# A change to a kernel

A Trainium2 kernel in raw Bass. Each change is traced through the code before it is run; then its result is given, and at the end why.

## The inputs

From the reference program:

~~~python
kernel_name = 'mk_prb_d1_jaxref_r8_ddfff2'
_drawn_inputs = setup_inputs
def setup_inputs(seed: int=0):
    np.random.seed(seed)
    _w = jnp.asarray
    def _L0_attn_setup():
        import jax, jax.numpy as jnp
        import numpy as np
        D_MODEL = 128
        N_HEADS = 16
        HEAD_DIM = D_MODEL // N_HEADS
        ROPE_BASE = 10000.0
        def _rope(q, k):
            S, Dh = (q.shape[1], q.shape[-1])
            inv_freq = 1.0 / ROPE_BASE ** (jnp.arange(0, Dh, 2, dtype=jnp.float32) / Dh)
            t = jnp.arange(S, dtype=jnp.float32)
            freqs = jnp.outer(t, inv_freq)
            emb = jnp.concatenate([freqs, freqs], axis=-1)
            cos = jnp.cos(emb)[None, :, None, :]
            sin = jnp.sin(emb)[None, :, None, :]
            def rotate_half(v):
                v1, v2 = (v[..., :Dh // 2], v[..., Dh // 2:])
                return jnp.concatenate([-v2, v1], axis=-1)
            return (q * cos + rotate_half(q) * sin, k * cos + rotate_half(k) * sin)
        key = jax.random.key(seed)
        ks = jax.random.split(key, 5)
        B, S = (1, 512)
        scale = 1.0 / np.sqrt(D_MODEL)
        x = jax.random.normal(ks[0], (B, S, D_MODEL), dtype=jnp.float32)
        Wq = jax.random.normal(ks[1], (D_MODEL, D_MODEL), dtype=jnp.float32) * scale
        Wk = jax.random.normal(ks[2], (D_MODEL, D_MODEL), dtype=jnp.float32) * scale
        Wv = jax.random.normal(ks[3], (D_MODEL, D_MODEL), dtype=jnp.float32) * scale
        Wo = jax.random.normal(ks[4], (D_MODEL, D_MODEL), dtype=jnp.float32) * scale
        return {'x': x, 'Wq': Wq, 'Wk': Wk, 'Wv': Wv, 'Wo': Wo}
    _L0_attn_in = _L0_attn_setup()
    def _L0_ffn_setup():
        import jax, jax.numpy as jnp
        import numpy as np
        B, N, C, F, E, K = (2, 256, 128, 512, 8, 2)
        key = jax.random.key(seed)
        k = jax.random.split(key, 6)
        xavier1 = float(np.sqrt(6.0 / (C + F)))
        xavier2 = float(np.sqrt(6.0 / (F + C)))
        return {'x': jax.random.normal(k[0], (B, N, C), dtype=jnp.float32), 'router_w': jax.random.normal(k[1], (E, C), dtype=jnp.float32) * 0.01, 'w1': jax.random.uniform(k[2], (E, F, C), dtype=jnp.float32, minval=-xavier1, maxval=xavier1), 'b1': jnp.zeros((E, F), dtype=jnp.float32), 'w2': jax.random.uniform(k[3], (E, C, F), dtype=jnp.float32, minval=-xavier2, maxval=xavier2), 'b2': jnp.zeros((E, C), dtype=jnp.float32)}
    _L0_ffn_in = _L0_ffn_setup()
    _d = {'L0_attn_x': _L0_attn_in['x'], 'L0_attn_Wq': _L0_attn_in['Wq'], 'L0_attn_Wk': _L0_attn_in['Wk'], 'L0_attn_Wv': _L0_attn_in['Wv'], 'L0_attn_Wo': _L0_attn_in['Wo'], 'L0_ffn_router_w': _L0_ffn_in['router_w'], 'L0_ffn_w1': _L0_ffn_in['w1'], 'L0_ffn_b1': _L0_ffn_in['b1'], 'L0_ffn_w2': _L0_ffn_in['w2'], 'L0_ffn_b2': _L0_ffn_in['b2']}
    _x0 = _d['L0_attn_x']
    _d['L0_attn_x'] = jax.random.normal(jax.random.fold_in(jax.random.key(seed), 1), (4, 1024, 128), dtype=_x0.dtype)
    del _x0
    return _d
def setup_inputs(seed=0):
    import zlib
    import numpy as np
    out = dict(_drawn_inputs(seed))
    spreads = {'L0_ffn_b1': (0.0, 0.1), 'L0_ffn_b2': (0.0, 0.1)}
    factors = {}
    for name, (base, spread) in spreads.items():
        noise = np.random.default_rng([zlib.crc32(name.encode()), seed]).standard_normal(out[name].shape)
        drawn = base * np.exp(spread * noise) if base else spread * noise
        out[name] = jnp.asarray(drawn.astype(out[name].dtype))
    for name, factor in factors.items():
        out[name] = (out[name] * factor).astype(out[name].dtype)
    return out
~~~

## The kernel

This version passes the check below. Parts that the changes do not touch are left out, as marked.

~~~python
from contextlib import ExitStack
import concourse.bass as bass
from concourse import mybir
F32 = mybir.dt.float32
BF16 = mybir.dt.bfloat16
ACT = mybir.ActivationFunctionType
ALU = mybir.AluOpType
AX_X = mybir.AxisListType.X
P = 128
B, S, C = 4, 1024, 128
T = S // P
NT = B * T
H, DH = 16, 8
HG = 4
G = H // HG
UNITS = B * G
E, F = 8, 512
FC = F // P
HALF = 512
PARTS = 3
KROWS = PARTS * PARTS * DH
KALL = KROWS + 2
SCALE = DH ** -0.5
BIG = 1e30
EPS = 1e-5
class Steps:
    def __init__(self, eng, sem, base=0):
        self.eng, self.sem, self.base, self.n = eng, sem, base, 0
    def done(self, ins):
        ins.then_inc(self.sem, 1)
        self.n += 1
    def settle(self):
        self.eng.wait_ge(self.sem, self.base + self.n)
def past(n):
    return not (isinstance(n, int) and n == 0)
def max_items():
    items = [(0, [0, 1, 2, 3], P), (1, [0, 1, 2, 3], 2 * P)]
    items += [(qb, hs, HALF) for qb in (2, 3) for hs in ([0, 1], [2, 3])]
    items += [(qb, [h], 2 * HALF) for qb in range(4, T) for h in range(HG)]
    return items
def attention_steps():
    return [(c, kb, max(0, kb - 4 * c) * P) for c in range(2) for kb in range(4 * c + 4)]
def block_program(nc, x, wq, wqs, wk, wks, wv, wo, router, w1, b1, w2, b2, cos_t, sin_t, consts, out,
                  parts_d, heads_d):
    ctx = ExitStack()
    with ctx:
        def sb(name, shape, dt=F32):
            return ctx.enter_context(nc.sbuf_tensor(name, shape, dt))
        def psum(name, shape):
            return ctx.enter_context(nc.psum_tensor(name, shape, F32))
        def sem(name):
            return ctx.enter_context(nc.semaphore(name))
        ITEMS, STEPS = max_items(), attention_steps()
        NI, NS = len(ITEMS), len(STEPS)
        MI = NI + 1
        W_END = 8
# ... lines 57 to 60 left out
        xnT = sb("xnT", [P, S])
        xnT_all = sb("xnT_all", [P, B * S])
        tq = sb("tq", [P, S])
        tk = sb("tk", [P, S])
        qr = sb("qr", [P, S])
        kr = sb("kr", [P, S])
        qsplit = sb("qsplit", [P, PARTS, S], BF16)
        ksplit = sb("ksplit", [P, PARTS, S], BF16)
        cos_s = sb("cos_s", [P, S])
        sin_s = sb("sin_s", [P, S])
# ... lines 71 to 73 left out
        v_all = sb("v_all", [P, UNITS, T, HG * DH])
        logits = sb("logits", [P, NT, E])
        r_a = sb("r_a", [P, NT, E])
        r_b = sb("r_b", [P, NT, E])
        one1 = sb("one1", [P, NT, E])
        one2 = sb("one2", [P, NT, E])
        gates = sb("gates", [P, NT, E])
        r_s = sb("r_s", [P, 4, NT])
# ... lines 82 to 87 left out
        qstk = [sb(f"qstk{i}", [KALL, HG, S], BF16) for i in range(2)]
        kstk = [sb(f"kstk{i}", [KALL, HG, S], BF16) for i in range(2)]
        probs = [sb(f"probs{i}", [P, HG, HALF]) for i in range(3)]
        vst = [sb(f"vst{i}", [P, T, HG, 32]) for i in range(2)]
        oraw = [sb(f"oraw{i}", [P, HALF]) for i in range(2)]
        mx = [sb(f"mx{i}", [P, HG, T]) for i in range(2)]
        mneg = [sb(f"mneg{i}", [P, P], BF16) for i in range(2)]
        mrow = [sb(f"mrow{i}", [2 * HG * T, P], BF16) for i in range(2)]
        w1_s = [sb(f"w1_s{i}", [P, F]) for i in range(2)]
        w2_s = [sb(f"w2_s{i}", [P, FC, C]) for i in range(2)]
        b1_s = sb("b1_s", [P, E, FC])
        hid = sb("hid", [P, FC, HALF])
        b2_blk = sb("b2_blk", [P, NT // 2, C])
        gT = sb("gT", [P, 2, P])
        bank = ctx.enter_context(nc.psum_tensor("bank", [P, 8, HALF], F32))
        pair = [bank[:, 2 * i:2 * i + 2, :].rearrange("p a b -> p (a b)") for i in range(4)]
        st = [bank[:, i, :] for i in range(3)]
        pv = bank[:, 3, :]
        ms = [pair[2], pair[3]]
# ... lines 107 to 115 left out
        mrow_stored = [sem(f"mrow_stored{i}") for i in range(2)]
        stack_loaded = [sem(f"stack_loaded{i}") for i in range(2)]
# ... lines 118 to 121 left out
        LN = 3
        def st_of(n):
            return st[n % 3]
        def item_slots(j):
            lo, hi = j * NI // W_END, (j + 1) * NI // W_END
            return range(lo, hi) if j < W_END else ()
        @block.sync
        def _(sp):
# ... lines 130 to 134 left out
            for tab, src in ((cos_s, cos_t), (sin_s, sin_t)):
                for h in range(H):
                    sp.dma_start(tab[h * DH:(h + 1) * DH, :], src).then_inc(s["tab_loaded"], 16)
            sp.wait_ge(s["x_loaded"], 16)
            for b in range(1, B):
                sp.dma_start(x_all[:, b * T:(b + 1) * T, :],
                             x[b * S:(b + 1) * S, :].rearrange("(t p) c -> p t c", p=P)).then_inc(s["x_loaded"], 16)
                sp.wait_ge(s["x_loaded"], 16 * (b + 1))
            sp.dma_start(b1_s[:], b1).then_inc(s["ffn_b_loaded"], 16)
            sp.wait_ge(s["ones_ready"], 1)
            for t in range(NT // 2):
                sp.dma_start(b2_blk[t * E:(t + 1) * E, t, :], b2).then_inc(s["ffn_b_loaded"], 16)
            def sequence(b):
                for n, (ready, tile) in enumerate(((s["q_split"], qsplit), (s["k_split"], ksplit))):
                    sp.wait_ge(ready, b + 1)
                    sp.dma_start(parts_d[n, :, bass.ds(b * G, G), :, :].rearrange("a g r s -> (g r) a s"),
                                 tile[:]).then_inc(s["scratch_written"], 16)
# ... lines 152 to 155 left out
            def load_stacks(u, par):
                for a in range(PARTS):
                    for r in range(PARTS):
                        at = (a * PARTS + r) * DH
                        for n, stk, part in ((0, qstk[par], a), (1, kstk[par], r)):
                            src = parts_d[n, part, bass.ds(u, 1), :, :]
                            sp.dma_start(stk[at:at + DH, :, :], src.rearrange("o (h d) s -> (o d) h s", d=DH)
                                         ).then_inc(stack_loaded[par], 16)
            def store_max_rows(u, par):
                sp.wait_ge(s["scores_read"], (u + 1) * MI)
                for n in range(2):
                    sp.dma_start(qstk[par][KROWS + n:KROWS + n + 1, :, :].rearrange("o h (t q) -> o (h t) q", q=P),
                                 mrow[par][n * HG * T:(n + 1) * HG * T, :]).then_inc(mrow_stored[par], 16)
            def store_heads(u, c):
                sp.wait_ge(s["heads_copied"], 2 * u + c + 1)
                for h in range(HG):
                    sp.dma_start(heads_d[bass.ds(u, 1), h, :, c * HALF:(c + 1) * HALF].rearrange("u r q -> (u r) q"),
                                 oraw[c][32 * h:32 * h + DH + 1, :]).then_inc(heads_stored[c], 16)
            def unit(i, j, last=False):
                u = 2 * i + j
                nxt = (1 - j)
                if not last:
                    if past(u):
                        sp.wait_ge(s["scoresT_made"], u * (NS * HG))
                    load_stacks(u + 1, nxt)
                store_heads(u, 0)
                if not last:
                    store_max_rows(u + 1, nxt)
                store_heads(u, 1)
            def load_expert(e):
                sp.dma_start(w1_s[e % 2][:], w1[e]).then_inc(w1_loaded[e % 2], 16)
                sp.dma_start(w2_s[e % 2][:], w2[e]).then_inc(w1_loaded[e % 2], 16)
            load_expert(0)
            load_expert(1)
            load_stacks(0, 0)
            store_max_rows(0, 0)
            unit(0, 0)
            unit(0, 1)
            with sp.Fori(1, UNITS // 2 - 1) as i:
                unit(i, 0)
                unit(i, 1)
            unit(UNITS // 2 - 1, 0)
            unit(UNITS // 2 - 1, 1, last=True)
# ... lines 199 to 224 left out
        def _(pool):
            k = Steps(pool, s["pool_step"])
            for i in range(2):
                k.done(pool.memset(kstk[i][64:KALL, :, :], 1.0))
                k.settle()
            k.done(pool.memset(b2_blk[:], 0.0))
            k.settle()
            pool.sem_inc(s["ones_ready"], 1)
# ... lines 233 to 247 left out
            def sequence(b):
                pool.wait_ge(s["xnT_ready"], b + 1)
                pool.tensor_copy(xnT_all[:, bass.ds(b * S, S)], xnT[:]).then_inc(s["xnT_kept"], 1)
            sequence(0)
            with pool.Fori(1, B) as b:
                sequence(b)
            def stage_v(u, par):
                pool.tensor_copy(vst[par][:, :, :, 0:DH],
                                 v_all[:, bass.ds(u, 1), :, :].rearrange("p o t (h d) -> p (o t) h d", d=DH)
                                 ).then_inc(s["v_staged"], 1)
            def unit(u, par, first, last):
                if not last:
                    if not first:
                        pool.wait_ge(s["probs_used"], u * NS)
                    stage_v(u + 1, 1 - par)
                for n, (c, kb, q0) in enumerate(STEPS):
                    if kb >= 4 * c:
                        pool.wait_ge(s["probs_made"], (u * NS + n + 1) * HG)
                        pool.sem_inc(s["diag_seen"], 1)
                        t = probs[n % 3][:, :, q0:q0 + P]
                        pool.affine_select(out=t, in_=t, compare_op=ALU.is_ge, fill=0.0, base=0,
                                           pattern=[[0, HG], [1, P]], channel_multiplier=-1
                                           ).then_inc(s["diag_masked"], 1)
            pool.wait_ge(s["v_copied"], B)
            stage_v(0, 0)
            unit(0, 0, True, False)
            unit(1, 1, False, False)
            with pool.Fori(1, UNITS // 2 - 1) as i:
                unit(2 * i, 0, False, False)
                unit(2 * i + 1, 1, False, False)
            unit(UNITS - 2, 0, False, False)
            unit(UNITS - 1, 1, False, True)
        @block.scalar
        def _(act):
            act.wait_ge(s["consts_ready"], 1)
            def sequence(b):
                act.wait_ge(s["ln_centered"], b + 1)
                nc.scalar.activation(sq[:], xc[:], ACT.Square).then_inc(s["ln_squared"], 1)
                act.wait_ge(s["ln_varsum"], b + 1)
                nc.scalar.activation(stat[:, 2, :], stat[:, 1, :], ACT.Sqrt, bias=eps_s[:], scale=1.0 / C
                                     ).then_inc(s["ln_std"], 1)
# ... lines 289 to 310 left out
            with act.Fori(1, B) as b:
                sequence(b)
            act.wait_ge(s["rt_shifted"], 1)
            nc.scalar.activation(r_b[:], r_a[:], ACT.Exp).then_inc(s["rt_exped"], 1)
            def unit(u, lead):
                for n, (c, kb, q0) in enumerate(STEPS):
                    if n >= 3 or not lead:
                        act.wait_ge(s["probs_used"], u * NS + n - 2)
                    for h in range(HG):
                        at = n * HG + h
                        act.wait_ge(s["scoresT_made"], u * (NS * HG) + at + 1)
                        nc.scalar.activation(probs[n % 3][:, h, q0:HALF], st_of(at)[:, 0:HALF - q0], ACT.Exp,
                                             scale=SCALE).then_inc(s["probs_made"], 1)
# ... lines 324 to 329 left out
                def chunk(i, e=e):
                    n = e * (NT // 4) + i
                    if past(n):
                        act.wait_ge(s["y_made"], n)
                    for f in range(FC):
                        act.wait_ge(s["hid_made"], n * FC + f + 1)
                        nc.scalar.activation(hid[:, f, :], bank[:, f, :], ACT.Relu, bias=b1_s[:, e, f:f + 1]
                                             ).then_inc(s["hid_ready"], 1)
# ... lines 338 to 342 left out
        def _(dve):
# ... lines 344 to 393 left out
            k = Steps(dve, s["rt_step"])
            def wide(col):
                return r_s[:, col, :].unsqueeze(2).broadcast_to([P, NT, E])
            em = em8.unsqueeze(1).broadcast_to([P, NT, E])
            dve.wait_ge(s["logits_copied"], B)
            k.done(v.reduce_max(r_s[:, 0, :], logits[:], AX_X))
            k.settle()
            v.tensor_tensor(r_a[:], logits[:], wide(0), ALU.subtract).then_inc(s["rt_shifted"], 1)
            dve.wait_ge(s["rt_exped"], 1)
            k.done(v.reduce_sum(r_s[:, 1, :], r_b[:], AX_X))
            k.settle()
# ... lines 405 to 407 left out
            for col, one in ((2, one1), (3, one2)):
# ... lines 409 to 411 left out
                k.done(v.tensor_tensor(r_a[:], r_b[:], wide(col), ALU.is_equal))
                k.settle()
                k.done(v.tensor_tensor(r_a[:], r_a[:], em, ALU.mult))
                k.settle()
                k.done(v.tensor_reduce(r_s[:, 1, :], r_a[:], AX_X, ALU.min))
# ... lines 417 to 429 left out
            k.done(v.tensor_tensor(gates[:], one1[:], wide(2), ALU.mult))
            k.done(v.tensor_tensor(r_b[:], one2[:], wide(3), ALU.mult))
            k.settle()
            v.tensor_tensor(gates[:], gates[:], r_b[:], ALU.add).then_inc(s["gates_ready"], 1)
            dve.wait_ge(s["consts_ready"], 1)
            def read_item(u, par, n):
                qb, hs, step = ITEMS[n]
                w = (qb + 1) * P
                at = ms[(par * MI + n) % 2]
                dve.wait_ge(s["scores_made"], u * MI + n + 1)
                src = at[:, 0:w] if len(hs) == 1 else at[:, 0:len(hs) * step].rearrange(
                    "p (h w) -> p h w", w=step)[:, :, 0:w]
                v.reduce_max(mx[par][:, hs[0]:hs[-1] + 1, qb], src, AX_X).then_inc(s["scores_read"], 1)
            def split_max(u, par):
                dve.wait_ge(s["scores_read"], u * MI + NI)
                m = mx[par][:].rearrange("p h t -> p (h t)")
                w = HG * T
                v.tensor_scalar(mneg[par][:, 0:w], m, -1.0, None, ALU.mult).then_inc(s["mneg_ready"], 1)
                dve.wait_ge(s["mneg_ready"], 2 * u + 1)
                v.scalar_tensor_tensor(mneg[par][:, w:2 * w], m, -1.0, mneg[par][:, 0:w], ALU.mult, ALU.subtract
                                       ).then_inc(s["mneg_ready"], 1)
            def copy_rows(u, par, seen):
                dve.wait_ge(s["scores_made"], u * MI + MI)
                if seen:
                    dve.wait_ge(mrow_stored[par], 16 * u if par == 0 else 16 * (u - 1))
                src = ms[(par * MI + NI) % 2][0:2 * HG * T, 0:P // 2].bitcast(BF16)
                dve.wait_ge(s["mneg_ready"], 2 * u + 2)
                v.tensor_copy(mrow[par][:], src).then_inc(s["scores_read"], 1)
            def heads_out(u, c, first):
                dve.wait_ge(s["probs_used"], u * NS + (4, NS)[c])
                if not first:
                    dve.wait_ge(heads_stored[c], 64 * u)
                v.tensor_copy(oraw[c][:], pv).then_inc(s["heads_copied"], 1)
            def unit(u, par, first, last):
                for j in range(NS):
                    if not last:
                        for n in item_slots(j):
                            read_item(u + 1, 1 - par, n)
                        if j == W_END - 1:
                            split_max(u + 1, 1 - par)
                        if j == W_END:
                            copy_rows(u + 1, 1 - par, not (first and par == 0))
                    if j == 3:
                        heads_out(u, 0, first and par == 0)
                    if j == NS - 1:
                        heads_out(u, 1, first and par == 0)
# ... lines 476 to 478 left out
            copy_rows(0, 0, False)
            unit(0, 0, True, False)
            unit(1, 1, True, False)
            with dve.Fori(1, UNITS // 2 - 1) as i:
                unit(2 * i, 0, False, False)
                unit(2 * i + 1, 1, False, False)
            unit(UNITS - 2, 0, False, False)
            unit(UNITS - 1, 1, False, True)
            for e in range(E):
                def chunk(i, e=e):
                    n = e * (NT // 4) + i
                    dve.wait_ge(s["y_made"], n + 1)
                    if past(n):
                        dve.wait_ge(s["y_added"], n * 4)
                    for t in range(4):
                        xt = x_all[:, bass.ds(i * 4 + t, 1), :].rearrange("p o c -> p (o c)")
                        v.scalar_tensor_tensor(xt, bank[:, 4, t * C:(t + 1) * C],
                                               gates[:, bass.ds(i * 4 + t, 1), e], xt, ALU.mult, ALU.add
                                               ).then_inc(s["y_added"], 1)
# ... lines 498 to 502 left out
            v.tensor_copy(gT[:].rearrange("p a b -> p (a b)"), bank[:, 5, 0:2 * P]).then_inc(s["gT_copied"], 1)
# ... lines 504 to 517 left out
        def _(pe):
# ... lines 519 to 521 left out
            def sequence(b):
# ... lines 523 to 543 left out
                for t in range(T):
                    last = mm(pair[2][:, t * E:(t + 1) * E], xnT[:, t * P:(t + 1) * P], w_router[:],
                              start=True, stop=True)
                last.then_inc(s["logits_made"], 1)
            sequence(0)
            with pe.Fori(1, B) as b:
                sequence(b)
            def score_item(u, par, n):
                qb, hs, step = ITEMS[n]
                w = (qb + 1) * P
                at = ms[(par * MI + n) % 2]
                if not (isinstance(u, int) and u * MI + n < 2):
                    pe.wait_ge(s["scores_read"], u * MI + n - 1)
                for i, h in enumerate(hs):
                    lhsT = qstk[par][0:KROWS, h, qb * P:(qb + 1) * P]
                    for k0 in range(0, w, HALF):
                        k1 = min(w, k0 + HALF)
                        mm(at[:, i * step + k0:i * step + k1], lhsT, kstk[par][0:KROWS, h, k0:k1],
                           start=True, stop=k1 < w)
                    last = mm(at[:, i * step + qb * P:i * step + w], ident_b[:], mask_b[:], start=False, stop=True)
                last.then_inc(s["scores_made"], 1)
            def turn_max(u, par):
                pe.wait_ge(s["mneg_ready"], 2 * u + 2)
                pe.wait_ge(s["scores_read"], u * MI + NI - 1)
                nc.tensor.transpose(ms[(par * MI + NI) % 2][:, 0:P // 2].bitcast(BF16), mneg[par][:],
                                    ident_b[:]).then_inc(s["scores_made"], 1)
            def scores(u, par, n, first):
                c, kb, q0 = STEPS[n]
                for h in range(HG):
                    at = n * HG + h
                    if not (first and at < 3):
                        pe.wait_ge(s["probs_made"], u * (NS * HG) + at - 2)
                    mm(st_of(at)[:, 0:HALF - q0], kstk[par][:, h, kb * P:(kb + 1) * P],
                       qstk[par][:, h, c * HALF + q0:(c + 1) * HALF], start=True, stop=True
                       ).then_inc(s["scoresT_made"], 1)
            def products(u, par, n, first):
                c, kb, q0 = STEPS[n]
                if n == 0:
                    pe.wait_ge(s["v_staged"], u + 1)
                if kb == 0 and not (first and c == 0):
                    pe.wait_ge(s["heads_copied"], 2 * u + c)
                pe.wait_ge(s["probs_made"], u * (NS * HG) + (n + 1) * HG)
                if kb >= 4 * c:
                    pe.wait_ge(s["diag_masked"], u * 8 + c * 4 + (kb - 4 * c) + 1)
                for h in range(HG):
                    last = mm(pv[32 * h:32 * h + 32, q0:HALF], vst[par][:, kb, h, :], probs[n % 3][:, h, q0:HALF],
                              start=kb == 0, stop=kb == 4 * c + 3)
                last.then_inc(s["probs_used"], 1)
                if kb == 4 * c + 3:
                    return True
            LEAD = 2
            def unit(u, par, first, last):
                for j in range(NS):
                    if j < NS - LEAD:
                        scores(u, par, j + LEAD, False)
                    elif not last:
                        if j == NS - LEAD:
                            pe.wait_ge(mrow_stored[1 - par], mrow_count(u + 1, 1 - par))
                        scores(u + 1, 1 - par, j + LEAD - NS, False)
                    if not last:
                        if j == 0:
                            pe.wait_ge(stack_loaded[1 - par], stack_count(u + 1, 1 - par))
                        for n in item_slots(j):
                            score_item(u + 1, 1 - par, n)
                        if j == W_END:
                            turn_max(u + 1, 1 - par)
                    products(u, par, j, first)
            def mrow_count(u, par):
                return 16 * (u + 2) if par == 0 else 16 * (u + 1)
            def stack_count(u, par):
                n = 16 * 2 * PARTS * PARTS // 2
                return n * (u + 2) if par == 0 else n * (u + 1)
# ... lines 616 to 619 left out
            pe.wait_ge(s["consts_ready"], 1)
            pe.wait_ge(stack_loaded[0], stack_count(0, 0))
            for n in range(NI):
                score_item(0, 0, n)
            turn_max(0, 0)
            pe.wait_ge(mrow_stored[0], mrow_count(0, 0))
            for n in range(LEAD):
                scores(0, 0, n, True)
            unit(0, 0, True, False)
            unit(1, 1, False, False)
            with pe.Fori(1, UNITS // 2 - 1) as i:
                unit(2 * i, 0, False, False)
                unit(2 * i + 1, 1, False, False)
            unit(UNITS - 2, 0, False, False)
            unit(UNITS - 1, 1, False, True)
            pe.wait_ge(s["heads_copied"], 2 * UNITS)
            for e in range(E):
                pe.wait_ge(w1_loaded[e % 2], 32 * (e // 2 + 1))
                def chunk(i, e=e):
                    n = e * (NT // 4) + i
                    for f in range(FC):
                        mm(bank[:, f, :], w1_s[e % 2][:, f * P:(f + 1) * P], xnT_all[:, bass.ds(i * HALF, HALF)],
                           start=True, stop=True).then_inc(s["hid_made"], 1)
                    pe.wait_ge(s["hid_ready"], (n + 1) * FC)
                    if past(n):
                        pe.wait_ge(s["y_added"], n * 4)
                    for t in range(4):
                        for f in range(FC):
                            last = mm(bank[:, 4, t * C:(t + 1) * C], hid[:, f, t * P:(t + 1) * P],
                                      w2_s[e % 2][:, f, :], start=f == 0, stop=f == FC - 1)
                    last.then_inc(s["y_made"], 1)
# ... lines 651 to 676 left out
def kernel(L0_attn_x, L0_attn_Wq, L0_attn_Wk, L0_attn_Wv, L0_attn_Wo, L0_ffn_router_w, L0_ffn_w1, L0_ffn_b1,
# ... lines 678 to 706 left out
    args = [nc.dram_tensor(f"in_{n}", a.shape, mybir.dt.from_np(a.dtype), kind="ExternalInput").ap()
            for n, a in arrays.items()]
    args.append(nc.dram_tensor("out_0", (B * S, C), F32, kind="ExternalOutput").ap())
    args.append(nc.dram_tensor("parts_d", (2, PARTS, UNITS, HG * DH, S), BF16, kind="Internal").ap())
    args.append(nc.dram_tensor("heads_d", (UNITS, HG, DH + 1, S), F32, kind="Internal").ap())
# ... lines 712 to 715 left out
~~~

## The check

Each version is built for the chip and then run in the instruction-level simulator with its race detector on. The run must end, and the outputs must be finite and agree with the reference within bounds. A version can fail by a data race, a semaphore race, a deadlock, NaN or inf, wrong values, a read of memory that it has not written, or a refusal by the build. The simulator fills memory that was never written with NaN and refuses most reads of bytes that still belong to an earlier tile. The race detector takes semaphore waits and drains, with what follows from them, as order. Queue order serves between TensorE's matmuls and transposes, except in the row-tile case below; on another engine it does not order a compute instruction's write after an earlier compute instruction's read, whatever the distance. It also counts as data races, when nothing orders them, two engines on one PSUM bank and 32-partition quadrant, reads included; two matmuls from different row tiles of one tiling mode into one bank and quadrant; and two Pool instructions in which different Q7 cores both read or both write the same 16 partitions, the cores being counted from each operand's start partition. A wait on an engine's compute instruction covers its earlier compute instructions. Most reads of SBUF or PSUM bytes last written under another tensor's name are refused, padding included.

## Change 1, to the kernel above

~~~diff
--- before.py
+++ after.py
@@ -33,6 +33,16 @@
         self.eng.wait_ge(self.sem, self.base + self.n)
 def past(n):
     return not (isinstance(n, int) and n == 0)
+def more(u, n):
+    return not isinstance(u, int) or u + n < UNITS
+def all_units(eng, unit):
+    for r in range(G):
+        unit(r, r)
+    with eng.Fori(1, B - 1) as b:
+        for r in range(G):
+            unit(b * G + r, r)
+    for r in range(G):
+        unit(UNITS - G + r, r)
 def max_items():
     items = [(0, [0, 1, 2, 3], P), (1, [0, 1, 2, 3], 2 * P)]
     items += [(qb, hs, HALF) for qb in (2, 3) for hs in ([0, 1], [2, 3])]
@@ -40,6 +50,24 @@
     return items
 def attention_steps():
     return [(c, kb, max(0, kb - 4 * c) * P) for c in range(2) for kb in range(4 * c + 4)]
+def plan_items(items, steps, first, turn):
+    cols = [HG * (HALF - q0) for _, _, q0 in steps]
+    ns = len(steps)
+    places = [(2, j) for j in range(first, ns)] + [(1, j) for j in range(turn)]
+    act = [HG * 190 + cols[(j + 2) % ns] / 1.2 for j in range(ns)]
+    room = [1.25 * act[j] - cols[(j + 2) % ns] / 2.4 - cols[j] / 2.2 for _, j in places]
+    room = [max(r, 0.0) for r in room]
+    weight = [len(hs) * ((qb + 1) * P + P) for qb, hs, _ in items]
+    plan = [[] for _ in steps]
+    n, spent, total, given = 0, 0.0, float(sum(weight)), 0.0
+    for (ahead, j), r in zip(places, room):
+        given += r / sum(room) * total
+        while n < len(items) and spent + weight[n] / 2 <= given + 1e-6:
+            plan[j].append((ahead, n))
+            spent += weight[n]
+            n += 1
+    assert n == len(items)
+    return plan
 def block_program(nc, x, wq, wqs, wk, wks, wv, wo, router, w1, b1, w2, b2, cos_t, sin_t, consts, out,
                   parts_d, heads_d):
     ctx = ExitStack()
@@ -53,7 +81,6 @@
         ITEMS, STEPS = max_items(), attention_steps()
         NI, NS = len(ITEMS), len(STEPS)
         MI = NI + 1
-        W_END = 8
         x_all = sb("x_all", [P, NT, C])
         xn = sb("xn", [P, T, C])
         xc = sb("xc", [P, T, C])
@@ -66,17 +93,17 @@
         kr = sb("kr", [P, S])
         qsplit = sb("qsplit", [P, PARTS, S], BF16)
         ksplit = sb("ksplit", [P, PARTS, S], BF16)
-        cos_s = sb("cos_s", [P, S])
-        sin_s = sb("sin_s", [P, S])
+        tabs = sb("tabs", [P, 2, S])
+        cos_s, sin_s = tabs[:, 0, :], tabs[:, 1, :]
         w_proj = sb("w_proj", [P, 6, C])
         w_router = sb("w_router", [P, E])
         stat = sb("stat", [P, 4, T])
         v_all = sb("v_all", [P, UNITS, T, HG * DH])
         logits = sb("logits", [P, NT, E])
-        r_a = sb("r_a", [P, NT, E])
+        r_a = xnT[:, 0 * NT * E:1 * NT * E].rearrange("p (t e) -> p t e", e=E)
         r_b = sb("r_b", [P, NT, E])
-        one1 = sb("one1", [P, NT, E])
-        one2 = sb("one2", [P, NT, E])
+        one1 = xnT[:, 1 * NT * E:2 * NT * E].rearrange("p (t e) -> p t e", e=E)
+        one2 = xnT[:, 2 * NT * E:3 * NT * E].rearrange("p (t e) -> p t e", e=E)
         gates = sb("gates", [P, NT, E])
         r_s = sb("r_s", [P, 4, NT])
         const_s = sb("const_s", [P, 2 * P + E])
@@ -85,20 +112,20 @@
         ident_b = sb("ident_b", [P, P], BF16)
         mask_b = sb("mask_b", [P, P], BF16)
         eps_s = sb("eps_s", [P, 1])
-        qstk = [sb(f"qstk{i}", [KALL, HG, S], BF16) for i in range(2)]
-        kstk = [sb(f"kstk{i}", [KALL, HG, S], BF16) for i in range(2)]
+        qstk = [sb(f"qstk{i}", [KALL, HG, S], BF16) for i in range(4)]
+        kstk = [sb(f"kstk{i}", [KALL, HG, S], BF16) for i in range(4)]
         probs = [sb(f"probs{i}", [P, HG, HALF]) for i in range(3)]
         vst = [sb(f"vst{i}", [P, T, HG, 32]) for i in range(2)]
-        oraw = [sb(f"oraw{i}", [P, HALF]) for i in range(2)]
+        oraw = [qsplit[:].rearrange("p a s -> p (a s)").bitcast(F32)[:, i * HALF:(i + 1) * HALF] for i in range(2)]
         mx = [sb(f"mx{i}", [P, HG, T]) for i in range(2)]
         mneg = [sb(f"mneg{i}", [P, P], BF16) for i in range(2)]
         mrow = [sb(f"mrow{i}", [2 * HG * T, P], BF16) for i in range(2)]
-        w1_s = [sb(f"w1_s{i}", [P, F]) for i in range(2)]
-        w2_s = [sb(f"w2_s{i}", [P, FC, C]) for i in range(2)]
+        w1_s = [tq[:, 0:F], tk[:, 0:F]]
+        w2_s = [t[:, 0:F].rearrange("p (f c) -> p f c", c=C) for t in (qr, kr)]
         b1_s = sb("b1_s", [P, E, FC])
-        hid = sb("hid", [P, FC, HALF])
-        b2_blk = sb("b2_blk", [P, NT // 2, C])
-        gT = sb("gT", [P, 2, P])
+        hid = tabs[:].rearrange("p a (b q) -> p (a b) q", q=HALF)
+        b2_blk = v_all[:].rearrange("p u t e -> p (u t e)")[:, 0:NT // 2 * C].rearrange("p (t c) -> p t c", c=C)
+        gT = ksplit[:].rearrange("p a s -> p (a s)").bitcast(F32)[:, 0:2 * P].rearrange("p (a b) -> p a b", b=P)
         bank = ctx.enter_context(nc.psum_tensor("bank", [P, 8, HALF], F32))
         pair = [bank[:, 2 * i:2 * i + 2, :].rearrange("p a b -> p (a b)") for i in range(4)]
         st = [bank[:, i, :] for i in range(3)]
@@ -114,7 +141,7 @@
         rec_ready att_ready proj_made out_ready out_stored xnT_kept""".split()
         s = {n: sem(n) for n in names}
         mrow_stored = [sem(f"mrow_stored{i}") for i in range(2)]
-        stack_loaded = [sem(f"stack_loaded{i}") for i in range(2)]
+        stack_loaded = [sem(f"stack_loaded{i}") for i in range(4)]
         heads_stored = [sem(f"heads_stored{i}") for i in range(2)]
         w1_loaded = [sem(f"w1_loaded{i}") for i in range(2)]
         heads_loaded = [sem(f"heads_loaded{i}") for i in range(2)]
@@ -122,9 +149,8 @@
         LN = 3
         def st_of(n):
             return st[n % 3]
-        def item_slots(j):
-            lo, hi = j * NI // W_END, (j + 1) * NI // W_END
-            return range(lo, hi) if j < W_END else ()
+        FIRST, TURN = 8, 7
+        plan = plan_items(ITEMS, STEPS, FIRST, TURN)
         @block.sync
         def _(sp):
             sp.dma_start(const_s[:], consts).then_inc(s["const_loaded"], 16)
@@ -141,9 +167,6 @@
                              x[b * S:(b + 1) * S, :].rearrange("(t p) c -> p t c", p=P)).then_inc(s["x_loaded"], 16)
                 sp.wait_ge(s["x_loaded"], 16 * (b + 1))
             sp.dma_start(b1_s[:], b1).then_inc(s["ffn_b_loaded"], 16)
-            sp.wait_ge(s["ones_ready"], 1)
-            for t in range(NT // 2):
-                sp.dma_start(b2_blk[t * E:(t + 1) * E, t, :], b2).then_inc(s["ffn_b_loaded"], 16)
             def sequence(b):
                 for n, (ready, tile) in enumerate(((s["q_split"], qsplit), (s["k_split"], ksplit))):
                     sp.wait_ge(ready, b + 1)
@@ -165,37 +188,33 @@
                 sp.wait_ge(s["scores_read"], (u + 1) * MI)
                 for n in range(2):
                     sp.dma_start(qstk[par][KROWS + n:KROWS + n + 1, :, :].rearrange("o h (t q) -> o (h t) q", q=P),
-                                 mrow[par][n * HG * T:(n + 1) * HG * T, :]).then_inc(mrow_stored[par], 16)
+                                 mrow[par % 2][n * HG * T:(n + 1) * HG * T, :]).then_inc(mrow_stored[par % 2], 16)
             def store_heads(u, c):
                 sp.wait_ge(s["heads_copied"], 2 * u + c + 1)
                 for h in range(HG):
                     sp.dma_start(heads_d[bass.ds(u, 1), h, :, c * HALF:(c + 1) * HALF].rearrange("u r q -> (u r) q"),
                                  oraw[c][32 * h:32 * h + DH + 1, :]).then_inc(heads_stored[c], 16)
-            def unit(i, j, last=False):
-                u = 2 * i + j
-                nxt = (1 - j)
-                if not last:
+            def unit(u, r):
+                if more(u, 3):
                     if past(u):
                         sp.wait_ge(s["scoresT_made"], u * (NS * HG))
-                    load_stacks(u + 1, nxt)
+                    load_stacks(u + 3, (r + 3) % 4)
                 store_heads(u, 0)
-                if not last:
-                    store_max_rows(u + 1, nxt)
+                if more(u, 1):
+                    store_max_rows(u + 1, (r + 1) % 4)
                 store_heads(u, 1)
             def load_expert(e):
                 sp.dma_start(w1_s[e % 2][:], w1[e]).then_inc(w1_loaded[e % 2], 16)
                 sp.dma_start(w2_s[e % 2][:], w2[e]).then_inc(w1_loaded[e % 2], 16)
             load_expert(0)
             load_expert(1)
-            load_stacks(0, 0)
+            for u in range(3):
+                load_stacks(u, u)
             store_max_rows(0, 0)
-            unit(0, 0)
-            unit(0, 1)
-            with sp.Fori(1, UNITS // 2 - 1) as i:
-                unit(i, 0)
-                unit(i, 1)
-            unit(UNITS // 2 - 1, 0)
-            unit(UNITS // 2 - 1, 1, last=True)
+            all_units(sp, unit)
+            sp.wait_ge(s["ones_ready"], 1)
+            for t in range(NT // 2):
+                sp.dma_start(b2_blk[t * E:(t + 1) * E, t, :], b2).then_inc(s["ffn_b_loaded"], 16)
             for e in range(2, E):
                 sp.wait_ge(s["y_made"], B * 2 * (e - 1))
                 load_expert(e)
@@ -224,12 +243,9 @@
         @block.gpsimd
         def _(pool):
             k = Steps(pool, s["pool_step"])
-            for i in range(2):
+            for i in range(4):
                 k.done(pool.memset(kstk[i][64:KALL, :, :], 1.0))
                 k.settle()
-            k.done(pool.memset(b2_blk[:], 0.0))
-            k.settle()
-            pool.sem_inc(s["ones_ready"], 1)
             for i in range(2):
                 k.done(pool.memset(mneg[i][:], 0.0))
                 k.settle()
@@ -255,11 +271,11 @@
                 pool.tensor_copy(vst[par][:, :, :, 0:DH],
                                  v_all[:, bass.ds(u, 1), :, :].rearrange("p o t (h d) -> p (o t) h d", d=DH)
                                  ).then_inc(s["v_staged"], 1)
-            def unit(u, par, first, last):
-                if not last:
-                    if not first:
+            def unit(u, r):
+                if more(u, 1):
+                    if past(u):
                         pool.wait_ge(s["probs_used"], u * NS)
-                    stage_v(u + 1, 1 - par)
+                    stage_v(u + 1, (r + 1) % 2)
                 for n, (c, kb, q0) in enumerate(STEPS):
                     if kb >= 4 * c:
                         pool.wait_ge(s["probs_made"], (u * NS + n + 1) * HG)
@@ -270,13 +286,9 @@
                                            ).then_inc(s["diag_masked"], 1)
             pool.wait_ge(s["v_copied"], B)
             stage_v(0, 0)
-            unit(0, 0, True, False)
-            unit(1, 1, False, False)
-            with pool.Fori(1, UNITS // 2 - 1) as i:
-                unit(2 * i, 0, False, False)
-                unit(2 * i + 1, 1, False, False)
-            unit(UNITS - 2, 0, False, False)
-            unit(UNITS - 1, 1, False, True)
+            all_units(pool, unit)
+            pool.wait_ge(s["v_staged"], UNITS)
+            pool.memset(b2_blk, 0.0).then_inc(s["ones_ready"], 1)
         @block.scalar
         def _(act):
             act.wait_ge(s["consts_ready"], 1)
@@ -311,7 +323,7 @@
             with act.Fori(1, B) as b:
                 sequence(b)
             act.wait_ge(s["rt_shifted"], 1)
-            nc.scalar.activation(r_b[:], r_a[:], ACT.Exp).then_inc(s["rt_exped"], 1)
+            nc.scalar.activation(r_b[:], r_a, ACT.Exp).then_inc(s["rt_exped"], 1)
             def unit(u, lead):
                 for n, (c, kb, q0) in enumerate(STEPS):
                     if n >= 3 or not lead:
@@ -396,9 +408,10 @@
                 return r_s[:, col, :].unsqueeze(2).broadcast_to([P, NT, E])
             em = em8.unsqueeze(1).broadcast_to([P, NT, E])
             dve.wait_ge(s["logits_copied"], B)
+            dve.wait_ge(s["xnT_kept"], B)
             k.done(v.reduce_max(r_s[:, 0, :], logits[:], AX_X))
             k.settle()
-            v.tensor_tensor(r_a[:], logits[:], wide(0), ALU.subtract).then_inc(s["rt_shifted"], 1)
+            v.tensor_tensor(r_a, logits[:], wide(0), ALU.subtract).then_inc(s["rt_shifted"], 1)
             dve.wait_ge(s["rt_exped"], 1)
             k.done(v.reduce_sum(r_s[:, 1, :], r_b[:], AX_X))
             k.settle()
@@ -409,11 +422,11 @@
                 k.settle()
                 k.done(v.reduce_max(r_s[:, col, :], r_b[:], AX_X))
                 k.settle()
-                k.done(v.tensor_tensor(r_a[:], r_b[:], wide(col), ALU.is_equal))
-                k.settle()
-                k.done(v.tensor_tensor(r_a[:], r_a[:], em, ALU.mult))
-                k.settle()
-                k.done(v.tensor_reduce(r_s[:, 1, :], r_a[:], AX_X, ALU.min))
+                k.done(v.tensor_tensor(r_a, r_b[:], wide(col), ALU.is_equal))
+                k.settle()
+                k.done(v.tensor_tensor(r_a, r_a, em, ALU.mult))
+                k.settle()
+                k.done(v.tensor_reduce(r_s[:, 1, :], r_a, AX_X, ALU.min))
                 k.settle()
                 k.done(v.tensor_tensor(one[:], em, wide(1), ALU.is_equal))
                 if col == 2:
@@ -427,63 +440,61 @@
                 k.settle()
                 k.done(v.tensor_tensor(r_s[:, col, :], r_s[:, col, :], r_s[:, 1, :], ALU.mult))
             k.settle()
-            k.done(v.tensor_tensor(gates[:], one1[:], wide(2), ALU.mult))
-            k.done(v.tensor_tensor(r_b[:], one2[:], wide(3), ALU.mult))
+            k.done(v.tensor_tensor(gates[:], one1, wide(2), ALU.mult))
+            k.done(v.tensor_tensor(r_b[:], one2, wide(3), ALU.mult))
             k.settle()
             v.tensor_tensor(gates[:], gates[:], r_b[:], ALU.add).then_inc(s["gates_ready"], 1)
             dve.wait_ge(s["consts_ready"], 1)
-            def read_item(u, par, n):
+            def read_item(u, r, n):
                 qb, hs, step = ITEMS[n]
                 w = (qb + 1) * P
-                at = ms[(par * MI + n) % 2]
+                at = ms[(r * MI + n) % 2]
                 dve.wait_ge(s["scores_made"], u * MI + n + 1)
                 src = at[:, 0:w] if len(hs) == 1 else at[:, 0:len(hs) * step].rearrange(
                     "p (h w) -> p h w", w=step)[:, :, 0:w]
-                v.reduce_max(mx[par][:, hs[0]:hs[-1] + 1, qb], src, AX_X).then_inc(s["scores_read"], 1)
-            def split_max(u, par):
+                v.reduce_max(mx[r % 2][:, hs[0]:hs[-1] + 1, qb], src, AX_X).then_inc(s["scores_read"], 1)
+            def split_max(u, r):
                 dve.wait_ge(s["scores_read"], u * MI + NI)
-                m = mx[par][:].rearrange("p h t -> p (h t)")
+                m = mx[r % 2][:].rearrange("p h t -> p (h t)")
                 w = HG * T
-                v.tensor_scalar(mneg[par][:, 0:w], m, -1.0, None, ALU.mult).then_inc(s["mneg_ready"], 1)
+                neg = mneg[r % 2]
+                v.tensor_scalar(neg[:, 0:w], m, -1.0, None, ALU.mult).then_inc(s["mneg_ready"], 1)
                 dve.wait_ge(s["mneg_ready"], 2 * u + 1)
-                v.scalar_tensor_tensor(mneg[par][:, w:2 * w], m, -1.0, mneg[par][:, 0:w], ALU.mult, ALU.subtract
+                v.scalar_tensor_tensor(neg[:, w:2 * w], m, -1.0, neg[:, 0:w], ALU.mult, ALU.subtract
                                        ).then_inc(s["mneg_ready"], 1)
-            def copy_rows(u, par, seen):
+            def copy_rows(u, r):
                 dve.wait_ge(s["scores_made"], u * MI + MI)
-                if seen:
-                    dve.wait_ge(mrow_stored[par], 16 * u if par == 0 else 16 * (u - 1))
-                src = ms[(par * MI + NI) % 2][0:2 * HG * T, 0:P // 2].bitcast(BF16)
                 dve.wait_ge(s["mneg_ready"], 2 * u + 2)
-                v.tensor_copy(mrow[par][:], src).then_inc(s["scores_read"], 1)
-            def heads_out(u, c, first):
+                if not isinstance(u, int) or u >= 2:
+                    dve.wait_ge(mrow_stored[r % 2], 16 * u if r % 2 == 0 else 16 * (u - 1))
+                src = ms[(r * MI + NI) % 2][0:2 * HG * T, 0:P // 2].bitcast(BF16)
+                v.tensor_copy(mrow[r % 2][:], src).then_inc(s["scores_read"], 1)
+            def heads_out(u, c):
                 dve.wait_ge(s["probs_used"], u * NS + (4, NS)[c])
-                if not first:
+                if past(u):
                     dve.wait_ge(heads_stored[c], 64 * u)
-                v.tensor_copy(oraw[c][:], pv).then_inc(s["heads_copied"], 1)
-            def unit(u, par, first, last):
+                v.tensor_copy(oraw[c], pv).then_inc(s["heads_copied"], 1)
+            def unit(u, r):
                 for j in range(NS):
-                    if not last:
-                        for n in item_slots(j):
-                            read_item(u + 1, 1 - par, n)
-                        if j == W_END - 1:
-                            split_max(u + 1, 1 - par)
-                        if j == W_END:
-                            copy_rows(u + 1, 1 - par, not (first and par == 0))
+                    for ahead, n in plan[j]:
+                        if more(u, ahead):
+                            read_item(u + ahead, (r + ahead) % 4, n)
+                    if j == TURN - 1 and more(u, 1):
+                        split_max(u + 1, (r + 1) % 4)
+                    if j == TURN and more(u, 1):
+                        copy_rows(u + 1, (r + 1) % 4)
                     if j == 3:
-                        heads_out(u, 0, first and par == 0)
+                        heads_out(u, 0)
                     if j == NS - 1:
-                        heads_out(u, 1, first and par == 0)
+                        heads_out(u, 1)
             for n in range(NI):
                 read_item(0, 0, n)
             split_max(0, 0)
-            copy_rows(0, 0, False)
-            unit(0, 0, True, False)
-            unit(1, 1, True, False)
-            with dve.Fori(1, UNITS // 2 - 1) as i:
-                unit(2 * i, 0, False, False)
-                unit(2 * i + 1, 1, False, False)
-            unit(UNITS - 2, 0, False, False)
-            unit(UNITS - 1, 1, False, True)
+            copy_rows(0, 0)
+            for j in range(FIRST, NS):
+                for _, n in plan[j]:
+                    read_item(1, 1, n)
+            all_units(dve, unit)
             for e in range(E):
                 def chunk(i, e=e):
                     n = e * (NT // 4) + i
@@ -500,7 +511,7 @@
                 with dve.Fori(int(e == 0), NT // 4) as i:
                     chunk(i)
             dve.wait_ge(s["gT_made"], 1)
-            v.tensor_copy(gT[:].rearrange("p a b -> p (a b)"), bank[:, 5, 0:2 * P]).then_inc(s["gT_copied"], 1)
+            v.tensor_copy(gT.rearrange("p a b -> p (a b)"), bank[:, 5, 0:2 * P]).then_inc(s["gT_copied"], 1)
             for b in range(B):
                 o, d = (xc, sq)[b % 2], (xn, hid)[b % 2]
                 o2 = o[:].rearrange("p t c -> p (t c)")
@@ -548,71 +559,70 @@
             sequence(0)
             with pe.Fori(1, B) as b:
                 sequence(b)
-            def score_item(u, par, n):
+            def score_item(u, r, n):
                 qb, hs, step = ITEMS[n]
                 w = (qb + 1) * P
-                at = ms[(par * MI + n) % 2]
+                at = ms[(r * MI + n) % 2]
                 if not (isinstance(u, int) and u * MI + n < 2):
                     pe.wait_ge(s["scores_read"], u * MI + n - 1)
                 for i, h in enumerate(hs):
-                    lhsT = qstk[par][0:KROWS, h, qb * P:(qb + 1) * P]
+                    lhsT = qstk[r][0:KROWS, h, qb * P:(qb + 1) * P]
                     for k0 in range(0, w, HALF):
                         k1 = min(w, k0 + HALF)
-                        mm(at[:, i * step + k0:i * step + k1], lhsT, kstk[par][0:KROWS, h, k0:k1],
+                        mm(at[:, i * step + k0:i * step + k1], lhsT, kstk[r][0:KROWS, h, k0:k1],
                            start=True, stop=k1 < w)
                     last = mm(at[:, i * step + qb * P:i * step + w], ident_b[:], mask_b[:], start=False, stop=True)
                 last.then_inc(s["scores_made"], 1)
-            def turn_max(u, par):
+            def turn_max(u, r):
                 pe.wait_ge(s["mneg_ready"], 2 * u + 2)
                 pe.wait_ge(s["scores_read"], u * MI + NI - 1)
-                nc.tensor.transpose(ms[(par * MI + NI) % 2][:, 0:P // 2].bitcast(BF16), mneg[par][:],
+                nc.tensor.transpose(ms[(r * MI + NI) % 2][:, 0:P // 2].bitcast(BF16), mneg[r % 2][:],
                                     ident_b[:]).then_inc(s["scores_made"], 1)
-            def scores(u, par, n, first):
+            def score(u, r, n, h):
                 c, kb, q0 = STEPS[n]
-                for h in range(HG):
-                    at = n * HG + h
-                    if not (first and at < 3):
-                        pe.wait_ge(s["probs_made"], u * (NS * HG) + at - 2)
-                    mm(st_of(at)[:, 0:HALF - q0], kstk[par][:, h, kb * P:(kb + 1) * P],
-                       qstk[par][:, h, c * HALF + q0:(c + 1) * HALF], start=True, stop=True
-                       ).then_inc(s["scoresT_made"], 1)
-            def products(u, par, n, first):
+                at = n * HG + h
+                if not (isinstance(u, int) and u * NS * HG + at < 3):
+                    pe.wait_ge(s["probs_made"], u * (NS * HG) + at - 2)
+                mm(st_of(at)[:, 0:HALF - q0], kstk[r][:, h, kb * P:(kb + 1) * P],
+                   qstk[r][:, h, c * HALF + q0:(c + 1) * HALF], start=True, stop=True
+                   ).then_inc(s["scoresT_made"], 1)
+            def products(u, r, n):
                 c, kb, q0 = STEPS[n]
                 if n == 0:
                     pe.wait_ge(s["v_staged"], u + 1)
-                if kb == 0 and not (first and c == 0):
+                if kb == 0 and (c or past(u)):
                     pe.wait_ge(s["heads_copied"], 2 * u + c)
                 pe.wait_ge(s["probs_made"], u * (NS * HG) + (n + 1) * HG)
                 if kb >= 4 * c:
                     pe.wait_ge(s["diag_masked"], u * 8 + c * 4 + (kb - 4 * c) + 1)
                 for h in range(HG):
-                    last = mm(pv[32 * h:32 * h + 32, q0:HALF], vst[par][:, kb, h, :], probs[n % 3][:, h, q0:HALF],
+                    last = mm(pv[32 * h:32 * h + 32, q0:HALF], vst[r % 2][:, kb, h, :], probs[n % 3][:, h, q0:HALF],
                               start=kb == 0, stop=kb == 4 * c + 3)
                 last.then_inc(s["probs_used"], 1)
-                if kb == 4 * c + 3:
-                    return True
             LEAD = 2
-            def unit(u, par, first, last):
+            def unit(u, r):
                 for j in range(NS):
-                    if j < NS - LEAD:
-                        scores(u, par, j + LEAD, False)
-                    elif not last:
-                        if j == NS - LEAD:
-                            pe.wait_ge(mrow_stored[1 - par], mrow_count(u + 1, 1 - par))
-                        scores(u + 1, 1 - par, j + LEAD - NS, False)
-                    if not last:
-                        if j == 0:
-                            pe.wait_ge(stack_loaded[1 - par], stack_count(u + 1, 1 - par))
-                        for n in item_slots(j):
-                            score_item(u + 1, 1 - par, n)
-                        if j == W_END:
-                            turn_max(u + 1, 1 - par)
-                    products(u, par, j, first)
-            def mrow_count(u, par):
-                return 16 * (u + 2) if par == 0 else 16 * (u + 1)
-            def stack_count(u, par):
-                n = 16 * 2 * PARTS * PARTS // 2
-                return n * (u + 2) if par == 0 else n * (u + 1)
+                    ahead, n = divmod(j + LEAD, NS)
+                    todo = [(u + a, (r + a) % 4, m) for a, m in plan[j] if more(u, a)]
+                    if ahead and n == 0 and more(u, 1):
+                        pe.wait_ge(mrow_stored[(r + 1) % 2], mrow_count(u + 1, r + 1))
+                    if j == FIRST and more(u, 2):
+                        pe.wait_ge(stack_loaded[(r + 2) % 4], stack_count(u + 2, (r + 2) % 4))
+                    for h in range(HG):
+                        if more(u, ahead):
+                            score(u + ahead, (r + ahead) % 4, n, h)
+                        if h and todo:
+                            score_item(*todo.pop(0))
+                    for item in todo:
+                        score_item(*item)
+                    if j == TURN and more(u, 1):
+                        turn_max(u + 1, (r + 1) % 4)
+                    products(u, r, j)
+            def mrow_count(u, r):
+                return 16 * (u + 2 - r % 2)
+            def stack_count(u, r):
+                n = 16 * 2 * PARTS * PARTS
+                return (n // 4) * (u - r + 4)
             pe.wait_ge(s["v_copied"], B)
             pe.wait_ge(s["logits_copied"], B)
             pe.wait_ge(s["k_used"], B)
@@ -622,16 +632,15 @@
             for n in range(NI):
                 score_item(0, 0, n)
             turn_max(0, 0)
+            pe.wait_ge(stack_loaded[1], stack_count(1, 1))
+            for j in range(FIRST, NS):
+                for _, n in plan[j]:
+                    score_item(1, 1, n)
             pe.wait_ge(mrow_stored[0], mrow_count(0, 0))
             for n in range(LEAD):
-                scores(0, 0, n, True)
-            unit(0, 0, True, False)
-            unit(1, 1, False, False)
-            with pe.Fori(1, UNITS // 2 - 1) as i:
-                unit(2 * i, 0, False, False)
-                unit(2 * i + 1, 1, False, False)
-            unit(UNITS - 2, 0, False, False)
-            unit(UNITS - 1, 1, False, True)
+                for h in range(HG):
+                    score(0, 0, n, h)
+            all_units(pe, unit)
             pe.wait_ge(s["heads_copied"], 2 * UNITS)
             for e in range(E):
                 pe.wait_ge(w1_loaded[e % 2], 32 * (e // 2 + 1))
~~~

### Trace

1. Hunks in diff order.
 - Helpers `more`, `all_units`, `plan_items`; `W_END` and `item_slots` go.
 - `cos_s`, `sin_s` become halves of `tabs`; `r_a`, `one1`, `one2` become views of `xnT`.
 - `qstk`, `kstk`, `stack_loaded` go from 2 to 4. `oraw` lies in `qsplit`, `w1_s` in `tq`/`tk`, `w2_s` in `qr`/`kr`, `hid` in `tabs`, `b2_blk` in `v_all`, `gT` in `ksplit`.
 - sync: the `ones_ready` wait and b2 loads move to after the units; stacks load three units ahead; `mrow[par % 2]`.
 - gpsimd: four `kstk` memsets; the `b2_blk` memset moves to the end.
 - scalar: `r_a` operand only.
 - vector: added `xnT_kept` wait; reads follow `plan`, some two units ahead; `copy_rows` guards rewritten.
 - tensor: `score` per head interleaved with `score_item`; new waits and counts.

2. Space. Added: 4 stacks × HG·S·2 = 4 × 8192 = 32768 bytes per partition. Removed: three router tiles 3072, `oraw` 4096, `w1_s` 4096, `w2_s` 4096, `hid` 8192, `b2_blk` 8192, `gT` 1024, in all 32768. `tabs` equals the two old tables. Net growth is zero.

3. Plan. `ITEMS` has 2 + 4 + 16 = 22 entries, MI = 23, NS = 12. Places are j = 8..11 (ahead 2), then j = 0..6 (ahead 1). Columns are 2048, 1536, 1024, 512, then five of 2048, then 1536, 1024, 512. Room is about 950 + 0.625·cols[j+2] − 0.45·cols[j], always positive. At the last place `given` reaches the total within rounding, and half a weight is slack, so `assert n == len(items)` holds. Order of production: items of u+1 end by j = 6, turn at j = 7, first items of u+2 from j = 8. `scores_made` therefore counts in strict unit order, as vector reads them.

4. Ends. Before unit 0, tensor and vector both do items 0..21 of unit 0, its turn, then `plan[8..11]` for unit 1. Unit 0 finishes unit 1 at j = 0..6. `all_units` runs 0..3, loop b = 1, 2 (4..11), then 12..15. At u = 14 `more(14, 2)` is false on both engines; at u = 15 `more(15, 1)` is false. Counts match.

5. Score banks. The slot is `(r * MI + n) % 2`, and u ≡ r mod 4, so parity equals that of u·23 + n. Item g waits `scores_read >= g - 1`, hence the read of g−2. Item 0 of unit 1 (g = 23) waits 22; item 1 (g = 24) waits 23, which is `copy_rows(0)`. No bank is overwritten early. Scores use banks 0..2, `pv` bank 3, items banks 4..7. Interleaving happens between whole items, so no accumulation group in a bank is cut by another.

6. Stacks. Each load adds 18 × 16 = 288. `stack_count` = 72·(u − r + 4): unit 0 gives 288, unit 4 gives 576, unit 13 (r = 1) gives 1152 = 4 × 288. Tensor waits for u+2 at j = 8 before its first item; unit 1 is waited in the prologue. Does `load_stacks(u + 3, ...)` overwrite a stack in use? It takes the slot of u−1 and waits `scoresT_made >= u * 48`, all scores of u−1, after which no instruction reads that stack. The next increments on that semaphore likewise come after tensor passed its wait.

7. Max rows. Each unit adds 32 to `mrow_stored[u % 2]`. `mrow_count`: u = 0 → 32, 1 → 32, 2 → 64, 3 → 64, 15 → 256 = 8 × 32. `copy_rows` at u = 2 waits 32, u = 3 waits 32, u = 4 waits 64: the store from two units back. `mx[r % 2]` is rewritten by unit u+2 from j = 8 of unit u; its last reader is `split_max(u)`, whose increment 2u+2 `copy_rows(u)` waits for on vector. That is a semaphore order. `mneg[r % 2]` was read by turn u, covered by `scores_made >= u * MI + MI`.

8. Can the engines lock? Unit u on tensor, j = 4: items need earlier reads; vector may stand at `heads_out(u, 0)`, needing `probs_used` u·12+4, already issued by products 3, and stores of u−1. Sync issued `store_heads(u - 1, 0)` before `store_max_rows(u)`. At j = 10 tensor waits the rows of u+1: vector's `copy_rows(u + 1)` sits at j = 7, after tensor's turn at j = 7; sync needs only `heads_copied` 2u+1 beforehand. At j = 8 the stack for u+2 was requested in sync's unit u−1. At j = 11 vector reads `plan[11]` before `heads_out(u, 1)`. Each edge points backwards.

9. Score and probs ring. 48 is divisible by 3, so `st_of(at)` is continuous across units. `score` waits 48u + at − 2, the exponent three back. Step j+2, head 3 needs the exponent of step j+2, head 0, which needs products j−1, already issued. `vst` parity: stage u+1 waits `probs_used >= u * NS`, freeing the buffer of u−1.

10. The removed early `ones_ready` wait also ordered `kstk` memsets (rows 64..73) before `load_stacks` (rows to 71). What orders them now? Each memset is settled before the gpsimd `xnT` copies, which increment `xnT_kept`. Reuse of `xnT` for batch 3 must follow gpsimd's read of batch 2; the waiting line there is left out, and sync waits `k_split` 4, downstream of it. For rows 72 and 73 and `mneg`, vector's added `wait_ge(s["xnT_kept"], B)` precedes `read_item`, and the first `score` follows `mrow_stored`, downstream of vector.

11. Views on `xnT`: 3 × 256 of 1024 columns. Tensor's last reads precede the logits matmul, covered by `logits_copied` B; gpsimd's read by `xnT_kept` B. The rewrite of `r_a` follows `rt_exped`. These are views of one tensor, so the name on those bytes is unchanged.

12. `oraw` over `qsplit`: the first write waits `probs_used` 4, downstream of `stack_loaded`, so of loads from `parts_d`. Sync's scratch wait is left out. `pv` is fully covered, all four 32-row groups at q0 = 0. `heads_stored[c]` 64u guards reuse.

13. `load_expert(0)` and `(1)` write `tq`, `tk`, `qr`, `kr` after sync's `q_split` and `k_split` waits for all batches. The splits come last in the rope chain as far as printed names show; the rope lines themselves are left out. Final head loads use `(xc, sq)` and `(xn, hid)`, as printed, so not these four, and `hid` keeps its former live range.

14. `hid` over `tabs`: ACT writes after `hid_made`, downstream of `heads_copied` 32, long after rope. `b2_blk` over `v_all`: 2048 of 4096 elements; gpsimd waits `v_staged >= UNITS`, so all its reads completed; then the memset increments `ones_ready` and sync loads. Consumers of `ffn_b_loaded` sit behind attention, and gpsimd and sync reach the memset and the b2 loads without them, so no cycle arises. `gT` over `ksplit`: 1024 bytes as F32, written after `gT_made`, long after `parts_d` was stored.

15. Weighing: counts, slots, parities and aliases close on printed lines, apart from left-out ones such as the rope, scratch and `xnT` waits. The riskiest new access is the stack load three units ahead, closed by `sp.wait_ge(s["scoresT_made"], u * (NS * HG))`; next is `kstk` against its memset, closed through `xnT_kept`. The forecast is a pass, with residual doubt on the unseen lines.

Verdict before the run: it passes the check (chance of passing: 83 in 100).

### Result

The version passed the check.

## Why change 1 passed

A near version failed with a data race:

~~~text
RaceCondition: Single-core race (core 0)
WRITE(xnT) without proper synchronization with prior op READ(xnT) which is Pool instruction #21, but this WRITE is only synchronized with Pool instructions through #20.
Prior Instruction I-1015 :  PL TensorCopy out=[dt.float32@xnT_all_set:R[Pool_tmp_1020][[4096, 128], [1, 1024]]] in=[dt.float32@xnT_set:[[1024, 128], [1, 1024]]]  update:S[xnT_kept]++1
Current Instruction I-2285 : DVE TensorTensor wait:S[rt_step]>=1 out=[dt.float32@xnT_set:[[1024, 128], [1, 256]]] in=[dt.float32@logits_set:[[256, 128], [1, 256]], dt.float32@r_s_set:[[128, 128], [1, 32], [0, 8]]] op=AluOpType.subtract  update:S[rt_shifted]++1
~~~

From that version to this one:

~~~diff
--- before.py
+++ after.py
@@ -409,4 +409,5 @@
             em = em8.unsqueeze(1).broadcast_to([P, NT, E])
             dve.wait_ge(s["logits_copied"], B)
+            dve.wait_ge(s["xnT_kept"], B)
             k.done(v.reduce_max(r_s[:, 0, :], logits[:], AX_X))
             k.settle()
~~~

The easiest place to break is the router scratch. The change turns `r_a`, `one1` and `one2` into views of `xnT`, which gpsimd still reads in `pool.tensor_copy(xnT_all[:, bass.ds(b * S, S)], xnT[:])`. The first overwrite is `v.tensor_tensor(r_a, logits[:], wide(0), ALU.subtract)` on columns 0 to 255. `dve.wait_ge(s["logits_copied"], B)` presumably follows from tensor's `logits_made` (the line that increments it is left out) and so covers tensor's reads of `xnT`, but not gpsimd's last copy.

The near version lacks only `dve.wait_ge(s["xnT_kept"], B)`. Its message names exactly this pair: I-1015, the Pool TensorCopy that updates `xnT_kept`, and I-2285, the DVE subtract, ordered with Pool only through #20 while the read is #21. With the wait, all B = 4 copies have completed before the subtract. The later `one1` and `one2` writes are on the same engine after the wait.

The rule is in the message: a write needs proper synchronization with a prior read of the same bytes on another engine, here the wait on `xnT_kept`. The Trainium skill also says that engines run in parallel and meet only through semaphores. Before the change, `r_a = sb("r_a", ...)` had its own bytes, so no such pair existed.

The other risk, stacks loaded three units ahead, is held by `sp.wait_ge(s["scoresT_made"], u * (NS * HG))`, which covers unit u−1, the slot's last user.

On a chip. No chip run of this version is shown, and a pass in the simulator leaves that open.

The trace in hindsight. Step 11 decided the case: it pairs gpsimd's read with `xnT_kept` and tensor's reads with `logits_copied`. Step 15 ranked the stack load above it, though the near run failed on `xnT`.

No step's conclusion proved false, but step 11 misstates one detail: it says that tensor's last reads of `xnT` precede the logits matmul, while the printed `mm(pair[2][:, t * E:(t + 1) * E], xnT[:, t * P:(t + 1) * P], w_router[:], ...)` reads `xnT` itself and is the last to do so. The cover by `logits_copied` holds all the same, since that matmul increments `logits_made`. Recounted: 32768 bytes added and removed, MI = 23, 288 per stack load, 32 per `mrow_stored` unit, 2048 of 4096 elements for `b2_blk`.

Step 10 (the `xnT` reuse wait), step 12 (the scratch wait), step 13 (rope reads, the final head loads) and step 14 (the consumers of `ffn_b_loaded`) rested partly on left-out lines. The pass settles these doubts for the simulator only.

To carry over. When scratch tiles become views of a buffer from an earlier phase, list every engine that reads that buffer and find a wait covering each one's last read before the first overwrite. A wait covering tensor's reads does not cover a gpsimd copy that no engine behind that wait has waited for.
